# A change to a kernel

A Trainium2 kernel in raw Bass. Each change is traced through the code before it is run; then its result is given, and at the end why.

## The inputs

From the reference program:

~~~python
kernel_name = 'mk_audio_tower_d2_tok_audfeat2048_r4_163c24'
~~~

The reference program's inputs, by name, type and shape:

~~~text
x: float32 [64, 375, 64]
L0_tok_W: float32 [1024, 512]
L0_tok_b: float32 [512]
L0_tok_g1: float32 [1024]
L0_tok_b1: float32 [1024]
L0_tok_g2: float32 [512]
L0_tok_b2: float32 [512]
L0_attn_Wq: float32 [512, 2048]
L0_attn_Wk: float32 [512, 1024]
L0_attn_Wv: float32 [512, 1024]
L0_attn_Wg: float32 [512, 8]
L0_attn_Wc: float32 [2048, 512]
L0_attn_bc: float32 [512]
L0_ffn_gate_w: float32 [16, 512]
L0_ffn_expert_bias: float32 [16]
L0_ffn_w_gate: float32 [16, 256, 512]
L0_ffn_w_up: float32 [16, 256, 512]
L0_ffn_w_down: float32 [16, 512, 256]
L0_ffn_sw_gate: float32 [256, 512]
L0_ffn_sw_up: float32 [256, 512]
L0_ffn_sw_down: float32 [512, 256]
L1_attn_Wq: float32 [512, 512]
L1_attn_Wk: float32 [512, 128]
L1_attn_Wv: float32 [512, 128]
L1_attn_Wo: float32 [512, 512]
L1_ffn_w_gate: float32 [2048, 512]
L1_ffn_w_up: float32 [2048, 512]
L1_ffn_w_down: float32 [512, 2048]
~~~

## The kernel

This version passes the check below. Parts that the changes do not touch are left out, as marked.

~~~python
from contextlib import ExitStack
import numpy as np
import concourse.bass as bass
from concourse import mybir
P = 128
SEQS, SL = 64, 23
T = SEQS * SL
NT = (T + P - 1) // P
TP = NT * P
AT = 4 * SL
CW = 4 * AT
CH = T // CW
DIN, D = 1024, 512
KI, KD = DIN // P, D // P
HEADS, REP, DH = 8, 2, 128
EXP = 16
# ... lines 17 to 22 left out
WS = 256.0
AS = 16.0
MAGIC = 12582912.0
# ... lines 26 to 32 left out
ds = bass.ds
def free(n):
    return n + 1
def ready(n):
    return n + 3
class Order:
    def __init__(self, eng, sem):
        self.eng, self.sem, self.at, self.n = eng, sem, 0, 0
# ... lines 41 to 50 left out
def pipeline(eng, n, steps, order=None, ordered=0):
    lags = max(lag for lag, _ in steps)
    first = lags + lags % 2
    def turn(t):
        for lag, step in steps:
            if 0 <= t - lag < n:
                step(t - lag, (t - lag) % 2, (t - lag) // 2)
    for t in range(first):
        turn(t)
    with eng.Fori(0, (n - first) // 2) as i:
        if order:
            order.enter(i, 2 * ordered)
        for u in range(2):
            for lag, step in steps:
                c = first + u - lag
                step(2 * i + c, c % 2, i + c // 2)
        if order:
            order.leave((n - first) // 2)
    for t in range(n, n + lags):
        turn(t)
def build(nc, t, out):
    ctx = ExitStack()
    with ctx:
        def sb(name, shape, dt=F32):
            return ctx.enter_context(nc.sbuf_tensor(name, shape, dt))
        def sem(name):
            return ctx.enter_context(nc.semaphore(name))
        h = sb("h", [P, NT, D])
        nT = [sb(f"nT_{x}", [P, KD, TP], F16) for x in ("hi", "lo")]
# ... lines 80 to 84 left out
        ident = sb("ident", [P, P])
# ... lines 86 to 95 left out
        gw = [sb(f"gw_{x}", [P, KD, HEADS + EXP], F16) for x in ("hi", "lo")]
        rt_in = sb("rt_in", [P, NT])
        rt_out = sb("rt_out", [P, NT])
        rq_in = sb("rq_in", [P, NT])
        rq_out = sb("rq_out", [P, NT])
# ... lines 101 to 107 stand in the diff
        asum = sb("asum", [P, 3])
        apart = sb("apart", [P, 3])
        wsc = sb("wsc", [P, 3])
        wdq = sb("wdq", [P, 3])
        wq_st = sb("wq_st", [P, 3, 1024])
        big = sb("big", [P, KD, TP])
        hact = [big[:, x, :].bitcast(F16).rearrange("p (i t) -> p i t", i=2) for x in range(2)]
        Sc = [big[:].rearrange("p a b -> p (a b)")[:, x * 16 * AT:(x + 1) * 16 * AT]
              .rearrange("p (h s) -> p h s", h=16) for x in range(4)]
        PT = st_a[:, 0:16 * AT].rearrange("p (h s) -> p h s", h=16)
        flat = big[:].rearrange("p a b -> p (a b)")
        ff = flat[:, 0:2 * FF].rearrange("p (a b) -> p a b", a=2)
        fi = flat[:, 2 * FF:2 * FF + FF // 2].bitcast(BF16)
        xn = flat.rearrange("p (k d) -> p k d", d=D)
        fT = nT[0][:].rearrange("p a b -> p (a b)")[:, 0:2 * FF].bitcast(BF16).rearrange("p (x a b) -> p x a b", x=2, b=P)
        og, sgl = [st_a[:, x * 1024:(x + 1) * 1024].rearrange("p (a b) -> p a b", a=2) for x in range(2)]
        ps = ctx.enter_context(nc.psum_tensor("ps", [P, 8, 512], F32))
        def phase(specs):
            with ExitStack() as c:
                return {n: c.enter_context(nc.sbuf_tensor(n, s, d)) for n, s, d in specs}
        A = phase([("xt", [P, 2, DIN], F32), ("xh", [P, 2, DIN], F32), ("g1", [P, KI], F32), ("g1s", [P, KI], F32),
                   ("b1", [P, KI], F32), ("b1b", [P, KI, P], F32), ("bst", [P, 6, 2, 6], F32), ("mv", [P, 6, 2], F32),
                   ("nb", [P, 6], F32), ("tb", [P, D], F32), ("g2", [P, D], F32), ("b2", [P, D], F32),
                   ("wt_hi", [P, KI, D], F16), ("wt_lo", [P, KI, D], F16), ("z", [P, 2, D], F32),
                   ("xT_hi", [P, 2, KI, P], F16), ("xT_lo", [P, 2, KI, P], F16)])
        B = phase([("lg", [P, HEADS, 16], F32), ("LG", [P, HEADS, 16], F32), ("lt", [P, 3, 128], F32),
                   ("lgh", [P, 16], F32), ("LGh", [P, 16], F32),
                   ("qk", [P, 3, CW], F32), ("v1", [P, 4, DH + 1], F32), ("Dg", [P, 4, AT], F32),
                   ("gt", [P, 4, AT], F32), ("E", [P, 4, AT], F32), ("sq", [P, 2, 2, REP, AT], F32),
# ... lines 137 to 143 stand in the diff
                ("qw", [P, 3, 8192], BF16)]}
            Dm = phase([("sg", [P, 2, CW], F32), ("ht", [P, 2, CW], F32)])
            Fm = phase([("qraw", [P, 5, CW], F32), ("qs", [P, 5, CW], F32), ("qr", [P, 5, CW], F32),
                        ("V1", [P, 4, G4 * HD], F32), ("mx", [P, 4, 16], F32), ("rd", [P, 16], F32)])
            Gm = phase([("jk", [P, D], F32), ("ssq", [P, NT], F32), ("am", [P, NT], F32), ("sm", [P, 3, NT], F32),
                        ("qi", [P, 2, D], BF16), ("qT", [P, KD, TP], BF16), ("dq", [P, NT], F32),
                        ("dqe", [P, 2, 2], F32), ("dqc", [P, 1], F32), ("dqd", [P, 2], F32), ("ssf", [P, 2, NF], F32),
                        ("amf", [P, 2, NF], F32), ("amg", [P, 2], F32), ("ssg", [P, 2], F32), ("smg", [P, 3, 2], F32)])
            qw = DG["qw"]
        consts_in = sem("consts_in")
        rows_in = sem("rows_in")
# ... lines 155 to 160 left out
        passed = sem("passed")
        rx_ask, rz_ask, rh_ask, rc_ask, re_ask, rf_ask, rq_ask, rg_ask = [sem(f"r{x}_ask") for x in "xzhcefqg"]
        rx_done, rz_done, rh_done, rc_done, re_done, rf_done, rq_done, rg_done = [sem(f"r{x}_done") for x in "xzhcefqg"]
        dve_o, act_o, pool_o = sem("dve_o"), sem("act_o"), sem("pool_o")
        gw_hi, gw_lo = sem("gw_hi"), sem("gw_lo")
# ... lines 166 to 172 stand in the diff
        b_pj, b_ev = sem("b_pj"), sem("b_ev")
        b_D, b_g, b_E = sem("b_D"), sem("b_g"), sem("b_E")
        b_sc, b_sq, b_a = sem("b_sc"), sem("b_sq"), sem("b_a")
        b_av, b_yn, b_yt, b_hi, b_lo = [sem(f"b_{x}") for x in ("av", "yn", "yt", "hi", "lo")]
# ... lines 177 to 183 stand in the diff
        pool_z = sem("pool_z")
        t_in, t_done = [sem("t_in0"), sem("t_in1")], sem("t_done")
        f_pj, f_ev, f_sh, f_cos, f_rope = [sem(f"f_{x}") for x in ("pj", "ev", "sh", "cos", "rope")]
        f_sc, f_mx, f_sb, f_ex, f_s, f_pt, f_pe = [sem(f"f_{x}") for x in ("sc", "mx", "sb", "ex", "s", "pt", "pe")]
        f_md = sem("f_md")
        f_av, f_hi, f_lo = [sem(f"f_{x}") for x in ("av", "hi", "lo")]
        w_mm, w_h, w_sq, w_q, w_tr, w_ev = [sem(f"w_{x}") for x in ("mm", "h", "sq", "q", "tr", "ev")]
        w_n, w_am, w_r, x_am = sem("w_n"), sem("w_am"), sem("w_r"), sem("x_am")
        x_gu, x_dq, x_sg, x_t, x_sq, x_q = [sem(f"x_{x}") for x in ("gu", "dq", "sg", "t", "sq", "q")]
        x_tr, x_ev, x_dn, x_og = [sem(f"x_{x}") for x in ("tr", "ev", "dn", "og")]
# ... lines 194 to 196 left out
        def _(sp):
            def unit_a(n):
                sp.dma_start(st_a[:], t["wa"][n]).then_inc(wa_in, 16)
            def unit_b(n):
                sp.dma_start(st_b[:], t["wb"][n]).then_inc(wb_in, 16)
# ... lines 202 to 225 left out
            sp.wait_ge(a_tb, 2)
            unit_a(0)
            with sp.Fori(0, HEADS) as i:
                sp.wait_ge(q_abs, 3 * i + 1)
                for m in range(3):
                    sp.dma_start(wq_st[:, m, :], t["ffq"][m, i]).then_inc(q_in, 16)
                sp.wait_ge(wa_lo, i + 1)
                unit_a(i + 1)
                sp.wait_ge(wb_lo, i + 1)
                unit_b(i + 1)
            with sp.Fori(HEADS, UNITS - 1) as i:
                sp.wait_ge(wa_lo, i + 1)
                unit_a(i + 1)
                sp.wait_ge(wb_lo, i + 1)
                unit_b(i + 1)
            sp.wait_ge(wa_lo, UNITS)
            sp.dma_start(st_a[:], t["wo"]).then_inc(wa_in, 16)
# ... lines 243 to 253 stand in the diff
        @block.gpsimd
        def _(pool):
# ... lines 256 to 258 left out
            def root(ask, n, src, dst, done):
                pool.wait_ge(ask, n + 1)
                nc.gpsimd.tensor_tensor(dst, src, neg_half[:, 0:src.shape[1]], ALU.pow).then_inc(done, 1)
# ... lines 262 to 264 left out
            def affine(k, p, half):
                pool.wait_ge(a_zn, k + 1)
                nc.gpsimd.tensor_tensor(A["z"][:, p, :], A["z"][:, p, :], A["g2"][:], ALU.mult).then_inc(pool_z, 1)
                pool.wait_ge(pool_z, k + 1)
                pool.sem_inc(passed, 1)
# ... lines 270 to 297 left out
            def cosine(c, j):
                pool.wait_ge(f_sh, 5 * c + j + 1)
                nc.gpsimd.tensor_tensor(Fm["qraw"][:, j, :], Fm["qraw"][:, j, :], cosT[:], ALU.mult).then_inc(f_cos, 1)
            def lower(n, a):
                pool.wait_ge(f_mx, n + 1)
                nc.gpsimd.tensor_tensor(Sc[a][0:AT], Sc[a][0:AT], Fm["mx"][0:AT, a].unsqueeze(2).broadcast_to([AT, 16, AT]),
                                        ALU.subtract).then_inc(f_sb, 1)
            for j in range(5):
                cosine(0, j)
            lower(0, 0)
            lower(1, 1)
            def rotary(i, last):
                for a in range(4):
# ... lines 311 to 320 stand in the diff
            root(rf_ask, 0, rt_in[:], rt_out[:], rf_done)
            root(rq_ask, 0, rq_in[:], rq_out[:], rq_done)
            pipeline(pool, NT, [(0, lambda k, p, half: root(rg_ask, k, rq_in[:, p:p + 1], rq_out[:, p:p + 1], rg_done))])
        @block.scalar
        def _(act):
            act.sem_inc(ln_nr, 2)
            act.sem_inc(b_ev, 2)
# ... lines 328 to 334 stand in the diff
            act.wait_ge(ones_set, 1)
            def split_hi(dst, src, scale, into, sem_out):
                nc.scalar.activation(dst, src, ACT.Copy, scale=scale).then_inc(sem_out, 1)
            def unit_a_hi(n, used=None, count=0):
# ... lines 339 to 341 left out
                nc.scalar.activation(wa[0][:].rearrange("p a b -> p (a b)"), st_a[:], ACT.Copy, scale=WS).then_inc(wa_hi, 1)
            def unit_b_hi(n, used=None, count=0):
                act.wait_ge(wb_in, 16 * (n + 1))
# ... lines 345 to 358 stand in the diff
                                     ps[:, bank, :].rearrange("p (a b) -> p a b", a=KD), ACT.Copy).then_inc(ln_hi, 1)
            for j in range(2):
                act.wait_ge(wt_in, 16 * (j + 1))
                act.wait_ge(a_g1, 1)
                for b in range(4):
                    ins = nc.scalar.activation(A["wt_hi"][:, 4 * j + b, :], st_a[:, b * D:(b + 1) * D], ACT.Identity,
                                               scale=A["g1s"][:, 4 * j + b:4 * j + b + 1])
                ins.then_inc(wt_hi, 1)
            act.wait_ge(consts_in, 144)
            nc.scalar.activation(gw[0][:], gst[:], ACT.Copy, scale=WS).then_inc(gw_hi, 1)
            def tok_high(k, p, half):
                act.wait_ge(a_mm, free(k))
                for j in range(2):
                    act.wait_ge(a_tr, 2 * k + j + 1)
                    nc.scalar.activation(A["xT_hi"][:, p, 4 * j:4 * j + 4, :],
                                         ps[:, j, :].rearrange("p (a b) -> p a b", a=4), ACT.Copy).then_inc(a_hi, 1)
            def x_norm(k, p, half):
                act.wait_ge(a_sx, k + 1)
                nc.scalar.activation(A["xh"][:, p, :], A["xt"][:, p, :], ACT.Identity, bias=A["nb"][:, p:p + 1],
                                     scale=rt_out[:, p:p + 1]).then_inc(a_norm, 1)
            def z_norm(k, p, half):
                act.wait_ge(a_sz, k + 1)
                nc.scalar.activation(A["z"][:, p, :], A["z"][:, p, :], ACT.Identity, bias=A["nb"][:, 2 + p:3 + p],
                                     scale=rt_out[:, 2 + p:3 + p]).then_inc(a_zn, 1)
            def h_norm(k, p, half):
                act.wait_ge(ln_st, k + 1)
                act.wait_ge(ln_tr, free(k))
                nc.scalar.activation(nrm[:, p, :], h[:, ds(k, 1), :].rearrange("p a b -> p (a b)"), ACT.Identity,
                                     bias=A["nb"][:, 4 + p:5 + p], scale=rt_out[:, 4 + p:5 + p]).then_inc(ln_nr, 1)
# ... lines 388 to 396 left out
            with act.Fori(0, HEADS) as i:
                for c in range(CH):
                    g = CH * i + c
                    for j in range(3):
                        act.wait_ge(b_pj, 5 * g + j + 1)
                        nc.scalar.activation(B["qk"][:, j, :], ps[:, (5 * c + j) % 2, 0:CW], ACT.Copy,
                                             scale=1.0 / WS).then_inc(b_ev, 1)
# ... lines 404 to 407 left out
                    nc.scalar.activation(B["v1"][0:AT, :, 0:DH],
                                         ps[0:AT, (5 * c + 4) % 2, :].rearrange("p (a b) -> p a b", a=4), ACT.Copy,
                                         scale=AS / WS).then_inc(b_ev, 1)
                    act.wait_ge(b_g, g + 1)
                    nc.scalar.activation(B["E"][0:AT], B["gt"][0:AT], ACT.Exp).then_inc(b_E, 1)
                    for j in range(2):
                        act.wait_ge(b_sc, 2 * g + j + 1)
                        nc.scalar.activation(B["sq"][0:AT, j].rearrange("p a r t -> p (a r t)"), ps[0:AT, 2 + j, 0:2 * REP * AT],
                                             ACT.Square, scale=float(DH) ** -0.5).then_inc(b_sq, 1)
                    for j in range(2):
                        act.wait_ge(b_yt, 2 * g + j + 1)
                        nc.scalar.activation(oh[:, :, j * 2 * AT:(j + 1) * 2 * AT],
                                             ps[:, 2 + j, 0:CW].rearrange("p (r t) -> p r t", r=REP), ACT.Copy).then_inc(b_hi, 1)
                    if c == 0:
                        for m in range(3):
                            if m == 0:
                                act.wait_ge(q_in, 48 * (i + 1))
                                act.wait_ge(q_sum, i + 1)
                            nc.scalar.activation(wq_st[:, m, :], wq_st[:, m, :], ACT.Abs,
# ... lines 427 to 437 stand in the diff
                                 scale=-1.0 / WS).then_inc(r_exp, 1)
            with act.Fori(0, EXP + 1) as e:
                for r0 in range(8):
# ... lines 441 to 443 left out
                    act.wait_ge(m_t, free(r))
                    nc.scalar.activation(Dm["sg"][:, r0 % 2, :], ps[:, 2 * (r0 % 2), 0:CW], ACT.Silu,
                                         scale=1.0 / WS).then_inc(m_sg, 1)
                    if r0 == 0:
                        act.wait_ge(m_acc, NT * e + 4)
                    act.wait_ge(m_t, ready(r))
                    nc.scalar.activation(hact[0][:, ib, c * CW:(c + 1) * CW], Dm["ht"][:, r0 % 2, :],
                                         ACT.Copy).then_inc(m_hi, 1)
# ... lines 452 to 456 left out
            def moved(c, j, first=False):
                act.wait_ge(f_pj, 6 * c + j + 1)
                if j == 5:
                    if not first:
                        act.wait_ge(f_av, 4 * c + 1)
                    nc.scalar.activation(Fm["V1"][0:AT], ps[0:AT, 7, :].rearrange("p (a d) -> p a d", a=4), ACT.Copy,
                                         scale=AS / WS).then_inc(f_ev, 1)
                else:
                    if not first:
                        act.wait_ge(f_rope, c)
                    nc.scalar.activation(Fm["qraw"][:, j, :], ps[:, 7, 0:CW], ACT.Copy, scale=1.0 / WS).then_inc(f_ev, 1)
            def exponential(n, a):
                act.wait_ge(f_sb, n + 1)
                nc.scalar.activation(Sc[a][0:AT], Sc[a][0:AT], ACT.Exp, scale=float(HD) ** -0.5).then_inc(f_ex, 1)
            for j in range(6):
                moved(0, j, True)
            act.wait_ge(wa_lo, UNITS + 1)
            exponential(0, 0)
            def rotary(i, last):
# ... lines 476 to 486 stand in the diff
                        if g == 0:
# ... lines 488 to 493 stand in the diff
                    nc.scalar.activation(nT[0][:, :, ds(i * CW + a * AT, AT)],
                                         ps[:, 6, 0:CW].rearrange("p (b t) -> p b t", b=KD), ACT.Copy).then_inc(f_hi, 1)
                    if a == 3 and not last:
                        moved(i + 1, 5)
# ... lines 498 to 520 stand in the diff
                    act.wait_ge(x_t, free(4 * k + f))
                    if f == 0:
                        act.wait_ge(x_dq, k + 1)
                    nc.scalar.activation(sgl[:, f % 2, :], ps[:, 2 * (f % 2), :], ACT.Silu,
                                         scale=Gm["dqe"][:, p, 0:1]).then_inc(x_sg, 1)
                def square(f):
                    act.wait_ge(x_t, ready(4 * k + f))
                    act.wait_ge(x_sq, 4 * k + f + 1)
                    nc.scalar.activation(Gm["jk"][:], ff[:, p, f * 512:(f + 1) * 512], ACT.Square,
                                         accum_out=Gm["ssf"][:, p, f:f + 1]).then_inc(x_sq, 1)
# ... lines 531 to 535 left out
            def f_turned(k, p, half):
                act.wait_ge(x_dn, free(k))
                for j in range(2):
# ... lines 539 to 545 stand in the diff
            pe.sem_inc(c_tr, 2)
            pe.sem_inc(f_av, 1)
# ... lines 548 to 553 stand in the diff
                pe.wait_ge(ln_nr, ready(n))
                pe.wait_ge(ln_lo, free(n))
                for b in range(KD):
                    ins = nc.tensor.transpose(ps[:, bank, b * P:(b + 1) * P], nrm[:, p, b * P:(b + 1) * P], ident[:])
                ins.then_inc(ln_tr, 1)
# ... lines 559 to 660 left out
            pe.wait_ge(q_sum, HEADS + 1)
            nc.tensor.matmul(ps[:, 0, 0:3], ones[:], asum[:], start=True, stop=True).then_inc(q_tot, 1)
            def route(k):
                pe.wait_ge(ln_lo, ready(NT + k))
                for b in range(KD):
                    ins = split3(ps[:, 6, ds(k * EXP, EXP)], [nT[x][:, b, ds(k * P, P)] for x in range(2)],
# ... lines 667 to 678 stand in the diff
            ins.then_inc(r_mm, 1)
            with pe.Fori(0, EXP + 1) as e:
                pe.wait_ge(wa_lo, HEADS + e + 1)
                for r0 in range(8):
                    r, c, ib = 8 * e + r0, r0 // 2, r0 % 2
                    pe.wait_ge(m_t, free(r))
# ... lines 685 to 690 left out
                pe.wait_ge(wb_lo, HEADS + e + 1)
                pe.wait_ge(m_pad, 2)
                for k in range(NT):
                    last = min((k * P + P - 1) // CW, CH - 1)
                    pe.wait_ge(m_lo, 8 * e + 2 * last + 2)
# ... lines 696 to 704 left out
            def project(c, j):
                pe.wait_ge(f_ev, 6 * c + j + 1)
                if j == 5:
                    for a in range(4):
                        for b in range(KD):
                            ins = split3(ps[0:AT, 7, a * P:(a + 1) * P], [nT[x][:, b, ds(c * CW + a * AT, AT)] for x in range(2)],
                                         [wkv[x][:, b, P:2 * P] for x in range(2)], b == 0, b == KD - 1)
                else:
                    for b in range(KD):
                        w = [wa[x][:, b, j * P:(j + 1) * P] if j < 4 else wkv[x][:, b, 0:P] for x in range(2)]
                        ins = split3(ps[:, 7, 0:CW], w, [nT[x][:, b, ds(c * CW, CW)] for x in range(2)], b == 0, b == KD - 1)
                ins.then_inc(f_pj, 1)
# ... lines 717 to 734 left out
            def weighted(c, n, a):
                pe.wait_ge(f_lo, n + 1)
                pe.wait_ge(f_ev, 6 * c + 7)
                for g in range(G4):
                    pe.wait_ge(f_pe, ready(4 * n + g))
# ... lines 740 to 746 left out
            def rotary(i, last):
                for a in range(4):
                    n = 4 * i + a
# ... lines 750 to 767 stand in the diff
            rotary(CH - 1, True)
            pe.wait_ge(wa_lo, UNITS + 1)
            def out_rows(k, p, half):
                pe.wait_ge(w_h, free(k))
                for b in range(KD):
                    ins = split3(ps[:, p, :], [nT[x][:, b, ds(k * P, P)] for x in range(2)],
                                 [wo[x][:, b, :] for x in range(2)], b == 0, b == KD - 1)
# ... lines 775 to 788 stand in the diff
                        for b in range(KD):
                            ins = nc.tensor.matmul(ps[:, 2 * (f % 2) + q, :], Gm["qT"][:, b, ds(k * P, P)],
                                                   qw[:, q, b * FF + f * 512:b * FF + (f + 1) * 512],
                                                   start=b == 0, stop=b == KD - 1)
                    ins.then_inc(x_gu, 1)
            def f_turn(k, p, half):
                pe.wait_ge(x_q, k + 1)
                for j in range(2):
                    pe.wait_ge(x_ev, 2 * k + j + 1)
                    for b in range(8):
                        ins = nc.tensor.transpose(ps[:, 4 + j, 64 * b:64 * b + 64].bitcast(BF16),
# ... lines 800 to 815 stand in the diff
            dve.sem_inc(ln_lo, 2)
# ... lines 817 to 819 left out
            dve.sem_inc(c_h, 2)
            dve.sem_inc(q_sum, 1)
            dve.sem_inc(f_md, 1)
# ... lines 823 to 829 stand in the diff
            order = Order(dve, dve_o)
            def split_lo(dst, src, hi, sem_out):
                V.scalar_tensor_tensor(dst, src, WS, hi, ALU.mult, ALU.subtract).then_inc(sem_out, 1)
# ... lines 833 to 838 left out
            def ask(src, scale, eps, dst, sem_out):
# ... lines 840 to 857 stand in the diff
                                nT[0][:, :, ds(k * P, P)], ALU.subtract).then_inc(ln_lo, 1)
            dve.wait_ge(rows_in, 80)
            V.tensor_scalar(A["g1s"][:], A["g1"][:], WS, None, ALU.mult).then_inc(a_g1, 1)
            for b in range(KI):
                ins = V.tensor_scalar(A["b1b"][:, b, :], ones[:], A["b1"][:, b:b + 1], None, ALU.mult)
# ... lines 863 to 937 left out
            with dve.Fori(0, HEADS) as i:
# ... lines 939 to 941 left out
                for c in range(CH):
# ... lines 943 to 958 left out
                    for j in range(2):
# ... lines 960 to 963 left out
                        V.tensor_tensor(B["yn"][0:AT, j], y[:, :, :, 0:DH],
                                        B["rn"][0:AT, j].unsqueeze(3).broadcast_to([AT, 2, REP, DH]), ALU.mult).then_inc(b_yn, 1)
                    for j in range(2):
                        dve.wait_ge(b_hi, 2 * g + j + 1)
                        V.tensor_tensor(B["yT_lo"][:, :, j * 2 * AT:(j + 1) * 2 * AT],
                                        ps[:, 2 + j, 0:CW].rearrange("p (r t) -> p r t", r=REP),
                                        B["yT_hi"][:, :, j * 2 * AT:(j + 1) * 2 * AT], ALU.subtract).then_inc(b_lo, 1)
# ... lines 971 to 976 left out
                order.leave(HEADS)
            dve.wait_ge(q_tot, 1)
            order(V.tensor_scalar(wdq[:], ps[:, 0, 0:3], 1.0 / (D * FF), 1e-5, ALU.mult, ALU.max))
            V.reciprocal(wsc[:], wdq[:]).then_inc(q_scl, 1)
# ... lines 981 to 990 stand in the diff
            order(V.tensor_scalar(sc, E1, 1.0, None, ALU.add))
            order(V.reciprocal(sc, sc))
            order(V.tensor_tensor(sbz, sc, ebias[:].unsqueeze(1).broadcast_to([P, NT, EXP]), ALU.add))
            for k in range(NT):
                ins = V.max(B["m8"][:, k, :], sbz[:, k, :])
# ... lines 996 to 1000 left out
            src, dst = eq, ca
            for s in (1, 2, 4, 8):
                V.tensor_copy(dst[:, :, 0:s], src[:, :, 0:s])
                order(V.tensor_tensor(dst[:, :, s:], src[:, :, s:], src[:, :, 0:EXP - s], ALU.add))
                src, dst = dst, (cb if dst is ca else ca)
# ... lines 1006 to 1018 left out
            with dve.Fori(0, EXP + 1) as e:
# ... lines 1020 to 1022 left out
                for r0 in range(8):
                    r, c, ib = 8 * e + r0, r0 // 2, r0 % 2
                    dve.wait_ge(m_sg, r + 1)
                    V.scalar_tensor_tensor(Dm["ht"][:, r0 % 2, :], ps[:, 2 * (r0 % 2) + 1, 0:CW], AS / WS,
                                           Dm["sg"][:, r0 % 2, :], ALU.mult, ALU.mult).then_inc(m_t, 1)
                    dve.wait_ge(m_hi, r + 1)
                    V.tensor_tensor(hact[1][:, ib, c * CW:(c + 1) * CW], Dm["ht"][:, r0 % 2, :],
                                    hact[0][:, ib, c * CW:(c + 1) * CW], ALU.subtract).then_inc(m_lo, 1)
                unit_a_lo(HEADS + e + 1)
                for k in range(NT):
                    dve.wait_ge(m_dn, NT * e + k + 1)
                    V.scalar_tensor_tensor(h[:, k, :], ps[:, 4 + k % 4, :], cwe[:, k:k + 1], h[:, k, :], ALU.mult,
                                           ALU.add).then_inc(m_acc, 1)
# ... lines 1036 to 1043 stand in the diff
                dve.wait_ge(f_ev, 6 * c + j + 2)
                dve.sem_inc(passed, 1)
                V.stream_shuffle(Fm["qs"][:, j, :], Fm["qraw"][:, j, :],
                                 [(x + HD // 2) % HD for x in range(HD)]).then_inc(f_sh, 1)
                dve.wait_ge(f_sh, 5 * c + j + 1)
                order(V.tensor_tensor(Fm["qs"][:, j, :], Fm["qs"][:, j, :], sinT[:], ALU.mult))
# ... lines 1050 to 1061 left out
            def weights(n, a):
                dve.wait_ge(f_ex, n + 1)
                order(V.tensor_reduce(Fm["rd"][0:AT], Sc[a][0:AT], AX.X, ALU.add))
                order(V.reciprocal(Fm["rd"][0:AT], Fm["rd"][0:AT]))
                V.tensor_tensor(Sc[a][0:AT], Sc[a][0:AT], Fm["rd"][0:AT].unsqueeze(2).broadcast_to([AT, 16, AT]),
                                ALU.mult).then_inc(f_s, 1)
# ... lines 1068 to 1072 left out
            weights(0, 0)
            def rotary(i, last):
                for a in range(4):
                    n = 4 * i + a
# ... lines 1077 to 1087 stand in the diff
                    dve.wait_ge(f_hi, n + 1)
                    cols = ds(i * CW + a * AT, AT)
                    V.tensor_tensor(nT[1][:, :, cols], ps[:, 6, 0:CW].rearrange("p (b t) -> p b t", b=KD),
                                    nT[0][:, :, cols], ALU.subtract).then_inc(f_lo, 1)
            with dve.Fori(0, CH - 1) as i:
                order.enter(i, 5 + 4 * 2)
                rotary(i, False)
                order.leave(CH - 1)
            rotary(CH - 1, True)
# ... lines 1097 to 1110 stand in the diff
                order(V.tensor_scalar(sm[0], sm[0], 1e-5, None, ALU.max))
                order(V.reciprocal(sm[1], sm[0]))
                order(V.scalar_tensor_tensor(sm[2], sm[1], 127.0, root, ALU.mult, ALU.mult))
            dve.wait_ge(w_sq, NT + 1)
            ask(Gm["ssq"][:], 1.0 / D, 1e-6, rq_in[:], rq_ask)
            dve.wait_ge(rq_done, 1)
            sm = [Gm["sm"][:, x, :] for x in range(3)]
            scales(Gm["am"][:], rq_out[:], sm)
            order(V.tensor_scalar(Gm["dq"][:], sm[0], 1.0 / 127.0, None, ALU.mult))
            def quantize(k, p, half):
                src = xn[:, ds(k, 1), :].rearrange("p a b -> p (a b)")
# ... lines 1122 to 1131 stand in the diff
                dve.wait_ge(x_dq, k + 1)
            def product(f):
                def step(k, p, half):
                    dve.wait_ge(x_sg, 4 * k + f + 1)
                    V.scalar_tensor_tensor(ff[:, p, f * 512:(f + 1) * 512], ps[:, 2 * (f % 2) + 1, :],
                                           Gm["dqe"][:, p, 1:2], sgl[:, f % 2, :], ALU.mult, ALU.mult).then_inc(x_t, 1)
                return step
            def chunk_max(f):
                def step(k, p, half):
                    dve.wait_ge(x_t, ready(4 * k + f))
                    V.tensor_reduce(Gm["amf"][:, p, f:f + 1], ff[:, p, f * 512:(f + 1) * 512], AX.X, ALU.max,
                                    apply_absolute_value=True).then_inc(x_am, 1)
                return step
            def ask_root(k, p, half):
# ... lines 1146 to 1150 left out
            def rescale(k, p, half):
# ... lines 1152 to 1154 left out
                order(V.tensor_scalar(Gm["dqd"][:, p:p + 1], g[0], wdq[:, 2:3], 1.0 / 127.0, ALU.mult, ALU.mult))
                order(V.tensor_scalar(ff[:, p, :], ff[:, p, :], g[2], MAGIC, ALU.mult, ALU.add))
            def f_integers(k, p, half):
                dve.wait_ge(x_tr, 2 * k + 2)
                V.tensor_scalar(fi[:], ff[:, p, :], MAGIC, 127.0, ALU.subtract, ALU.min).then_inc(x_q, 1)
# ... lines 1160 to 1170 stand in the diff
    seq = np.arange(AT) // SL
    same = seq[:, None] == seq[None, :]
# ... lines 1173 to 1182 left out
    return dict(ident=np.eye(P, dtype=np.float32), tri=tri, mask=mask, maskT=np.ascontiguousarray(mask.T),
                cos=np.ascontiguousarray(cos[p][:, lane].T), sin=np.ascontiguousarray(sin[p][:, lane].T))
# ... lines 1185 to 1232 left out
~~~

## The check

Each version is built for the chip and then run in the instruction-level simulator with its race detector on. The run must end, and the outputs must be finite and agree with the reference within bounds. A version can fail by a data race, a semaphore race, a deadlock, NaN or inf, wrong values, a read of memory that it has not written, or a refusal by the build. The simulator fills memory that was never written with NaN and refuses most reads of bytes that still belong to an earlier tile.

## Change 1, to the kernel above

~~~diff
--- before.py
+++ after.py
@@ -101,7 +101,6 @@
         neg_half = sb("neg_half", [P, NT])
         bst12 = sb("bst12", [P, NT, 6])
         mv12 = sb("mv12", [P, NT, 2])
-        nb12 = sb("nb12", [P, NT])
         nrm = sb("nrm", [P, 2, D])
         cw = sb("cw", [P, EXP + 1, NT])
         cwe = sb("cwe", [P, NT])
@@ -137,7 +136,7 @@
                    ("a", [P, 2, 2, REP, AT], F32), ("rn", [P, 2, 2, REP], F32),
                    ("yn", [P, 2, 2, REP, DH], F32), ("yT_hi", [P, REP, CW], F16),
                    ("yT_lo", [P, REP, CW], F16),
-                   ("cs", [P, 2, KD, P], F32), ("rt", [P, 8, NT, EXP], F32), ("m8", [P, NT, 8], F32),
+                   ("rt", [P, 8, NT, EXP], F32), ("m8", [P, NT, 8], F32),
                    ("need", [P, NT], F32)])
         with ExitStack() as c:
             DG = {n: c.enter_context(nc.sbuf_tensor(n, s, d)) for n, s, d in [
@@ -166,7 +165,7 @@
         a_norm, a_tr, a_hi, a_lo = sem("a_norm"), sem("a_tr"), sem("a_hi"), sem("a_lo")
         a_sx, a_sz, a_zn, a_row, a_b1, a_tb, a_g1 = [sem(f"a_{x}") for x in ("sx", "sz", "zn", "row", "b1", "tb", "g1")]
         a_mm, a_h = sem("a_mm"), sem("a_h")
-        ln_st, ln_nr, ln_tr = sem("ln_st"), sem("ln_nr"), sem("ln_tr")
+        ln_st, ln_nr, ln_tr, ln_bs = sem("ln_st"), sem("ln_nr"), sem("ln_tr"), sem("ln_bs")
         ln_hi, ln_lo = sem("ln_hi"), sem("ln_lo")
         g_mm, g_e1, g_ln, g_lg, g_cum, g_done = [sem(f"gate_{x}") for x in
                                                 ("mm", "exp", "ln", "log", "cum", "done")]
@@ -177,7 +176,7 @@
         b_wc, b_acc = sem("b_wc"), sem("b_acc")
         acc_set = sem("acc_set")
         q_in, q_abs, q_sum, q_tot, q_scl = [sem(f"q_{x}") for x in ("in", "abs", "sum", "tot", "scl")]
-        c_cp, c_tr, c_h = sem("c_cp"), sem("c_tr"), sem("c_h")
+        c_tr, c_h = sem("c_tr"), sem("c_h")
         r_mm, r_exp, r_done = sem("r_mm"), sem("r_exp"), sem("r_done")
         m_gu, m_sg, m_t, m_hi, m_lo = [sem(f"m_{x}") for x in ("gu", "sg", "t", "hi", "lo")]
         m_dn, m_acc, m_pad = sem("m_dn"), sem("m_acc"), sem("m_pad")
@@ -243,11 +242,11 @@
             with sp.Fori(0, NT // 2 - 1) as i:
                 for p in range(2):
                     k = 2 * i + p
-                    sp.wait_ge(x_og, ready(k))
+                    sp.wait_ge(x_og, k + 2)
                     sp.dma_start(out[ds(k * P, P), :], og[:, p, :]).then_inc(out_st[p], 16)
             for k in (NT - 2, NT - 1):
                 rows = T - k * P if k == NT - 1 else P
-                sp.wait_ge(x_og, ready(k))
+                sp.wait_ge(x_og, k + 2)
                 sp.dma_start(out[k * P:k * P + rows, :], og[0:rows, k % 2, :]).then_inc(out_st[k % 2], 16)
             for p in range(2):
                 sp.wait_ge(out_st[p], 16 * (NT // 2) + 16)
@@ -311,10 +310,14 @@
                     blocks = () if last else ((0, 1, 2), (3, 4), (), ())[a]
                     for j in blocks[0:1]:
                         cosine(i + 1, j)
+                    if a == 1:
+                        for j in blocks[1:]:
+                            cosine(i + 1, j)
                     if not last or a < 2:
                         lower(4 * i + a + 2, (a + 2) % 4)
-                    for j in blocks[1:]:
-                        cosine(i + 1, j)
+                    if a == 0:
+                        for j in blocks[1:]:
+                            cosine(i + 1, j)
             with pool.Fori(0, CH - 1) as i:
                 rotary(i, False)
             rotary(CH - 1, True)
@@ -328,7 +331,7 @@
             act.sem_inc(q_abs, 1)
             act.sem_inc(f_ev, 1)
             act.sem_inc(f_pe, 2)
-            act.sem_inc(w_ev, 2)
+            act.sem_inc(w_ev, 1)
             act.sem_inc(w_sq, 1)
             act.sem_inc(x_sq, 1)
             act.sem_inc(x_ev, 2)
@@ -345,14 +348,8 @@
                 if used is not None:
                     act.wait_ge(used, count)
                 nc.scalar.activation(wb[0][:].rearrange("p a b -> p (a b)"), st_b[:], ACT.Copy, scale=WS).then_inc(wb_hi, 1)
-            def ln_norm(use, k, p):
-                act.wait_ge(ln_tr, free(use * NT + k))
-                nc.scalar.activation(nrm[:, p, :], h[:, ds(k, 1), :].rearrange("p a b -> p (a b)"), ACT.Identity,
-                                     bias=nb12[:, ds(k, 1)], scale=rt_out[:, ds(k, 1)]).then_inc(ln_nr, 1)
             def ln_rows(use):
-                act.wait_ge(ln_st, use + NT)
-                pipeline(act, NT, [(0, lambda k, p, half: ln_norm(use, k, p)),
-                                   (1, lambda k, p, half: ln_high(use * NT + k, k, 4 + p))])
+                pipeline(act, NT, [(0, lambda k, p, half: ln_high(use * NT + k, k, 4 + p))])
             def ln_high(n, k, bank):
                 act.wait_ge(ln_tr, ready(n))
                 nc.scalar.activation(nT[0][:, :, ds(k * P, P)],
@@ -427,11 +424,6 @@
                                                  accum_out=apart[:, m:m + 1]).then_inc(q_abs, 1)
                 unit_a_hi(i + 1, b_pj, 5 * CH * (i + 1))
                 unit_b_hi(i + 1, b_wc, 4 * CH * (i + 1))
-            act.wait_ge(b_acc, 4 * CH * HEADS + 2)
-            def c_copy(k, p, half):
-                act.wait_ge(c_tr, free(k))
-                nc.scalar.activation(B["cs"][:, p], big[:, :, ds(k * P, P)], ACT.Copy).then_inc(c_cp, 1)
-            pipeline(act, NT, [(0, c_copy)])
             ln_rows(1)
             act.wait_ge(r_mm, 1)
             nc.scalar.activation(B["rt"][:, 0], ps[:, 6, 0:NT * EXP].rearrange("p (a b) -> p a b", a=NT), ACT.Exp,
@@ -476,11 +468,7 @@
                 for a in range(4):
                     n = 4 * i + a
                     blocks = () if last else ((0, 1, 2), (3, 4), (), ())[a]
-                    for j in blocks[0:1]:
-                        moved(i + 1, j)
-                    if not last or a < 3:
-                        exponential(n + 1, (a + 1) % 4)
-                    for j in blocks[1:2]:
+                    for j in blocks[0:2]:
                         moved(i + 1, j)
                     for g in range(G4):
                         act.wait_ge(f_pt, 4 * n + g + 1)
@@ -488,6 +476,8 @@
                             act.wait_ge(f_av, n + 1)
                         nc.scalar.activation(PT[0:AT, 4 * g:4 * g + 4, :].rearrange("p a b -> p (a b)"),
                                              ps[0:AT, g % 2, 0:CW], ACT.Copy).then_inc(f_pe, 1)
+                    if not last or a < 3:
+                        exponential(n + 1, (a + 1) % 4)
                     for j in blocks[2:]:
                         moved(i + 1, j)
                     act.wait_ge(f_av, n + 2)
@@ -498,23 +488,17 @@
             with act.Fori(0, CH - 1) as i:
                 rotary(i, False)
             rotary(CH - 1, True)
-            act.wait_ge(ln_st, NT + 3)
-            def f_norm(k, p, half):
-                nc.scalar.activation(xn[:, ds(k, 1), :].rearrange("p a b -> p (a b)"),
-                                     h[:, ds(k, 1), :].rearrange("p a b -> p (a b)"), ACT.Identity,
-                                     bias=nb12[:, ds(k, 1)], scale=rt_out[:, ds(k, 1)]).then_inc(w_n, 1)
             def f_square(k, p, half):
                 act.wait_ge(w_n, k + 1)
                 act.wait_ge(w_sq, k + 1)
                 nc.scalar.activation(Gm["jk"][:], xn[:, ds(k, 1), :].rearrange("p a b -> p (a b)"), ACT.Square,
                                      accum_out=Gm["ssq"][:, ds(k, 1)]).then_inc(w_sq, 1)
             def f_turned_rows(k, p, half):
-                act.wait_ge(w_tr, k + 1)
+                act.wait_ge(w_tr, ready(k))
                 nc.scalar.activation(Gm["qT"][:, :, ds(k * P, P)],
-                                     ps[:, 2 + p, 0:256].bitcast(BF16).rearrange("p (a b) -> p a b", a=KD),
+                                     ps[:, 7, 0:256].bitcast(BF16).rearrange("p (a b) -> p a b", a=KD),
                                      ACT.Copy).then_inc(w_ev, 1)
-            pipeline(act, NT, [(0, f_norm), (1, f_square)])
-            pipeline(act, NT, [(0, f_turned_rows)])
+            pipeline(act, NT, [(0, f_square)])
             def gated(k, p, half):
                 def silu(f):
                     act.wait_ge(x_gu, 4 * k + f + 1)
@@ -539,7 +523,7 @@
                     act.wait_ge(x_tr, 2 * k + j + 3)
                     nc.scalar.activation(fT[:, p, 8 * j:8 * j + 8, :].rearrange("p a b -> p (a b)"),
                                          ps[:, 4 + j, :].bitcast(BF16), ACT.Copy).then_inc(x_ev, 1)
-            pipeline(act, NT, [(0, gated), (1, f_turned)])
+            pipeline(act, NT, [(1, gated), (0, f_turned_rows), (2, f_turned)])
         @block.tensor
         def _(pe):
             pe.sem_inc(ln_tr, 2)
@@ -548,6 +532,7 @@
             pe.sem_inc(a_mm, 2)
             pe.sem_inc(x_tr, 2)
             pe.sem_inc(x_dn, 2)
+            pe.sem_inc(w_tr, 2)
             pe.wait_ge(consts_in, 144)
             pe.wait_ge(ones_set, 1)
             def ln_turn(n, p, bank):
@@ -667,12 +652,13 @@
                                  [gw[x][:, b, HEADS:] for x in range(2)], b == 0, b == KD - 1)
                 return ins
             def c_turn(k, p, half):
-                pe.wait_ge(c_cp, k + 1)
                 pe.wait_ge(c_h, free(k))
                 for b in range(KD):
-                    ins = nc.tensor.transpose(ps[:, 2 + p, b * P:(b + 1) * P], B["cs"][:, p, b, :], ident[:])
+                    ins = nc.tensor.transpose(ps[:, 2 + p, b * P:(b + 1) * P], big[:, b, k * P:(k + 1) * P], ident[:])
                 ins.then_inc(c_tr, 1)
-            pipeline(pe, NT, [(0, c_turn)])
+            pe.wait_ge(b_acc, 4 * CH * HEADS + 2)
+            for k in range(NT):
+                c_turn(k, k % 2, k // 2)
             pipeline(pe, NT, [(0, lambda k, p, half: ln_turn(NT + k, p, 4 + p))])
             for k in range(NT):
                 ins = route(k)
@@ -750,18 +736,13 @@
                     ahead = lambda: scores(i + (a + 2) // 4, n + 2, (a + 2) % 4)
                     if not last and a < 2:
                         project(i + 1, 3 * a)
-                    if a < 2:
+                    if a < 2 or a == 3 and not last:
                         ahead()
-                        if not last:
-                            project(i + 1, 3 * a + 1)
+                    if not last and a < 2:
+                        project(i + 1, 3 * a + 1)
                     turn(n, a)
-                    if not last:
-                        if a == 0:
-                            project(i + 1, 2)
-                        if a >= 2:
-                            ahead()
-                        if a == 3:
-                            project(i + 1, 5)
+                    if not last and a != 1:
+                        [lambda: project(i + 1, 2), None, ahead, lambda: project(i + 1, 5)][a]()
                     weighted(i, n, a)
             with pe.Fori(0, CH - 1) as i:
                 rotary(i, False)
@@ -775,14 +756,15 @@
                 ins.then_inc(w_mm, 1)
             def q_turn(k, p, half):
                 pe.wait_ge(w_q, k + 1)
-                pe.wait_ge(w_ev, free(k))
+                pe.wait_ge(w_ev, k + 1)
                 for b in range(KD):
-                    ins = nc.tensor.transpose(ps[:, 2 + p, 64 * b:64 * b + 64].bitcast(BF16), Gm["qi"][:, p, b * P:(b + 1) * P],
+                    ins = nc.tensor.transpose(ps[:, 7, 64 * b:64 * b + 64].bitcast(BF16), Gm["qi"][:, p, b * P:(b + 1) * P],
                                               identb[:])
                 ins.then_inc(w_tr, 1)
             pipeline(pe, NT, [(0, out_rows)])
-            pipeline(pe, NT, [(0, q_turn)])
             def gate_up(k, fs):
+                if fs[0] == 0:
+                    pe.wait_ge(w_ev, k + 2)
                 for f in fs:
                     pe.wait_ge(x_t, free(4 * k + f))
                     for q in range(2):
@@ -800,16 +782,15 @@
                                                   fi[:, (8 * j + b) * P:(8 * j + b + 1) * P], identb[:])
                     ins.then_inc(x_tr, 1)
             def down(k, p, half):
-                pe.wait_ge(x_og, free(k))
+                pe.wait_ge(x_og, k + 1)
                 pe.wait_ge(x_ev, 2 * k + 4)
                 for b in range(FF // P):
-                    ins = nc.tensor.matmul(ps[:, 6 + p, :], fT[:, p, b, :], qw[:, 2, b * D:(b + 1) * D],
+                    ins = nc.tensor.matmul(ps[:, 6, :], fT[:, p, b, :], qw[:, 2, b * D:(b + 1) * D],
                                            start=b == 0, stop=b == FF // P - 1)
                 ins.then_inc(x_dn, 1)
             pe.wait_ge(t_done, 1)
-            pe.wait_ge(w_ev, NT + 2)
-            pipeline(pe, NT, [(0, lambda k, p, half: gate_up(k, (0, 1))), (2, down),
-                              (0, lambda k, p, half: gate_up(k, (2, 3))), (1, f_turn)])
+            pipeline(pe, NT, [(1, lambda k, p, half: gate_up(k, (0, 1))), (0, q_turn), (3, down),
+                              (1, lambda k, p, half: gate_up(k, (2, 3))), (2, f_turn)])
         @block.vector
         def _(dve):
             V = nc.vector
@@ -823,7 +804,7 @@
             dve.sem_inc(f_lo, 1)
             dve.sem_inc(w_h, 2)
             dve.sem_inc(x_t, 2)
-            dve.sem_inc(x_og, 2)
+            dve.sem_inc(x_og, 1)
             dve.sem_inc(b_acc, 2)
             dve.sem_inc(m_acc, 4)
             dve.wait_ge(ones_set, 2)
@@ -840,18 +821,22 @@
                 V.tensor_scalar(dst, src, scale, eps, ALU.mult, ALU.add).then_inc(sem_out, 1)
             def row(k):
                 return h[:, ds(k, 1), :].rearrange("p a b -> p (a b)")
-            def ln_stats(use, asked, done):
-                dve.sem_inc(passed, 1)
-                for k in range(NT):
-                    ins = V.bn_stats(bst12[:, k, :], h[:, k, :])
-                order(ins)
+            def tile_stats(k, p, half):
+                V.bn_stats(bst12[:, ds(k, 1), :].rearrange("p a b -> p (a b)"), row(k)).then_inc(ln_bs, 1)
+            def deviations(use, asked, done):
+                dve.wait_ge(ln_bs, NT * use)
                 dve.sem_inc(passed, 1)
                 for k in range(NT):
                     ins = V.bn_aggr(mv12[:, k, :], bst12[:, k, :])
                 order(ins)
                 ask(mv12[:, :, 1], 1.0, 1e-5, rt_in[:], asked)
                 dve.wait_ge(done, 1)
-                V.scalar_tensor_tensor(nb12[:], mv12[:, :, 0], -1.0, rt_out[:], ALU.mult, ALU.mult).then_inc(ln_st, 1)
+            def normed(dst, k, sem_out):
+                V.tensor_scalar(dst, row(k), mv12[:, ds(k, 1), 0], rt_out[:, ds(k, 1)], ALU.subtract,
+                                ALU.mult).then_inc(sem_out, 1)
+            def ln_norm(use, k, p):
+                dve.wait_ge(ln_tr, free(use * NT + k))
+                normed(nrm[:, p, :], k, ln_nr)
             def ln_low(n, k, bank):
                 dve.wait_ge(ln_hi, n + 1)
                 V.tensor_tensor(nT[1][:, :, ds(k * P, P)], ps[:, bank, :].rearrange("p (a b) -> p a b", a=KD),
@@ -981,10 +966,13 @@
             def c_add(k, p, half):
                 dve.wait_ge(c_tr, ready(k))
                 V.tensor_tensor(row(k), ps[:, 2 + p, :], row(k), ALU.add).then_inc(c_h, 1)
-            pipeline(dve, NT, [(0, c_add)])
-            dve.wait_ge(c_h, NT + 2)
-            ln_stats(1, rc_ask, rc_done)
-            pipeline(dve, NT, [(0, lambda k, p, half: ln_low(NT + k, k, 4 + p))])
+            def c_stats(k, p, half):
+                dve.wait_ge(c_h, k + 3)
+                dve.sem_inc(passed, 1)
+                tile_stats(k, p, half)
+            pipeline(dve, NT, [(0, c_add), (1, c_stats)])
+            deviations(1, rc_ask, rc_done)
+            pipeline(dve, NT, [(0, lambda k, p, half: ln_norm(1, k, p)), (1, lambda k, p, half: ln_low(NT + k, k, 4 + p))])
             rt = B["rt"]
             E1, sc, sbz, gt_, eq, ca, cb, sel = [rt[:, x] for x in range(8)]
             dve.wait_ge(r_exp, 1)
@@ -1036,8 +1024,12 @@
                 unit_b_lo(HEADS + e + 1)
                 order.leave(EXP + 1)
             dve.wait_ge(m_acc, 4 + NT * (EXP + 1))
-            ln_stats(2, re_ask, re_done)
-            pipeline(dve, NT, [(0, lambda k, p, half: ln_low(2 * NT + k, k, 4 + p))])
+            dve.sem_inc(passed, 1)
+            for k in range(NT):
+                tile_stats(k, k % 2, k // 2)
+            deviations(2, re_ask, re_done)
+            pipeline(dve, NT, [(0, lambda k, p, half: ln_norm(2, k, p)),
+                               (1, lambda k, p, half: ln_low(2 * NT + k, k, 4 + p))])
             dve.wait_ge(wa_hi, UNITS + 1)
             split_lo(wo[1][:].rearrange("p a b -> p (a b)"), st_a[:], wo[0][:].rearrange("p a b -> p (a b)"), wa_lo)
             def rotate(c, j):
@@ -1077,11 +1069,15 @@
                     blocks = () if last else ((0, 1, 2), (3, 4), (), ())[a]
                     for j in blocks[0:1]:
                         rotate(i + 1, j)
-                    if not last or a < 3:
+                    if a == 2:
                         weights(n + 1, (a + 1) % 4)
                     if not last or a < 2:
                         masked(n + 2, (a + 2) % 4)
-                    for j in blocks[1:]:
+                    for j in blocks[1:2]:
+                        rotate(i + 1, j)
+                    if a != 2 and (not last or a < 3):
+                        weights(n + 1, (a + 1) % 4)
+                    for j in blocks[2:]:
                         rotate(i + 1, j)
                     if a == 1 and not last:
                         rotated(i + 1)
@@ -1097,14 +1093,19 @@
             def w_add(k, p, half):
                 dve.wait_ge(w_mm, k + 1)
                 V.scalar_tensor_tensor(row(k), ps[:, p, :], 1.0 / (WS * AS), row(k), ALU.mult, ALU.add).then_inc(w_h, 1)
-            pipeline(dve, NT, [(0, w_add)])
-            dve.wait_ge(w_h, NT + 2)
-            ln_stats(3, rf_ask, rf_done)
+            def w_stats(k, p, half):
+                dve.wait_ge(w_h, k + 3)
+                dve.sem_inc(passed, 1)
+                tile_stats(k, p, half)
+            pipeline(dve, NT, [(0, w_add), (1, w_stats)])
+            deviations(3, rf_ask, rf_done)
+            def f_norm(k, p, half):
+                normed(xn[:, ds(k, 1), :].rearrange("p a b -> p (a b)"), k, w_n)
             def largest(k, p, half):
                 dve.wait_ge(w_n, k + 1)
                 V.tensor_reduce(Gm["am"][:, ds(k, 1)], xn[:, ds(k, 1), :].rearrange("p a b -> p (a b)"), AX.X, ALU.max,
                                 apply_absolute_value=True).then_inc(w_am, 1)
-            pipeline(dve, NT, [(0, largest)])
+            pipeline(dve, NT, [(0, f_norm), (1, largest)])
             dve.wait_ge(w_am, NT)
             def scales(am, root, sm):
                 order(V.tensor_tensor(sm[0], am, root, ALU.mult))
@@ -1122,10 +1123,9 @@
                 V.tensor_scalar(src, src, Gm["sm"][:, 2, ds(k, 1)], MAGIC, ALU.mult, ALU.add).then_inc(w_r, 1)
             def integers(k, p, half):
                 dve.wait_ge(w_r, k + 1)
-                dve.wait_ge(w_ev, free(k))
+                dve.wait_ge(w_tr, free(k))
                 V.tensor_scalar(Gm["qi"][:, p, :], xn[:, ds(k, 1), :].rearrange("p a b -> p (a b)"), MAGIC, 127.0,
                                 ALU.subtract, ALU.min).then_inc(w_q, 1)
-            pipeline(dve, NT, [(0, quantize), (1, integers)])
             def dequantizers(k, p, half):
                 order(V.tensor_copy(Gm["dqc"][:], Gm["dq"][:, ds(k, 1)]))
                 V.tensor_scalar(Gm["dqe"][:, p, :], wdq[:, 0:2], Gm["dqc"][:, 0:1], None, ALU.mult).then_inc(x_dq, 1)
@@ -1160,11 +1160,12 @@
             def finish(k, p, half):
                 dve.wait_ge(x_dn, ready(k))
                 dve.wait_ge(out_st[p], 16 * (half + 1))
-                V.scalar_tensor_tensor(og[:, p, :], ps[:, 6 + p, :], Gm["dqd"][:, p:p + 1], row(k), ALU.mult,
+                V.scalar_tensor_tensor(og[:, p, :], ps[:, 6, :], Gm["dqd"][:, p:p + 1], row(k), ALU.mult,
                                        ALU.add).then_inc(x_og, 1)
-            pipeline(dve, NT, [(0, dequantizers), (0, product(0)), (0, product(1)), (1, rescale), (1, f_integers),
-                               (0, product(2)), (0, chunk_max(0)), (0, chunk_max(1)), (0, product(3)),
-                               (0, chunk_max(2)), (0, chunk_max(3)), (0, ask_root), (2, finish)], order, 1 + 2 + 4 + 2)
+            pipeline(dve, NT, [(0, quantize), (0, integers), (1, dequantizers), (1, product(0)), (1, product(1)), (2, rescale),
+                               (2, f_integers), (1, product(2)), (1, chunk_max(0)), (1, chunk_max(1)), (1, product(3)),
+                               (1, chunk_max(2)), (1, chunk_max(3)), (1, ask_root), (3, finish)],
+                     order, 1 + 2 + 4 + 2)
 _CONSTS = {}
 def constants():
     pos = np.arange(AT) % SL
~~~

### Trace

1. Hunks in order.
 - `nb12`, `cs` and `c_cp` are removed. `ln_bs` is added.
 - SP waits on `x_og` with `k + 2`.
 - Pool, ACT, PE and DVE `rotary` bodies are reordered.
 - `w_ev` starts at 1, `x_og` at 1, `w_tr` at 2.
 - The norm work of uses 1 to 3 moves from ACT to DVE (`normed`, `mv12`, `rt_out`).
 - ACT `c_copy` goes. PE transposes `big` directly into banks 2 and 3.
 - `tile_stats` writes `bst12` per tile.
 - `q_turn` uses bank 7 only, `down` uses bank 6 only.
 - `quantize` and `integers` join the final DVE pipeline at lag 0, and the other steps shift by one. `q_turn` and `f_turned_rows` join the PE and ACT pipelines likewise.

2. Constants. T = 1472, NT = 12, TP = 1536, CH = 4. `qw` has 8192 columns indexed `b * FF + f * 512` with b and f below 4, so FF = 2048. Space shrinks, so no sum is needed.

3. Do `c_cp` or `nb12` leave a dangling reader? Every printed use is removed with them. PE now has `pe.wait_ge(b_acc, 4 * CH * HEADS + 2)` = 130, the value ACT waited for. The operand `big[:, b, k * P:(k + 1) * P]` is a static [128, 128] SBUF slice, legal for PE. `c_h` starts at 2, and `free(k)` = k + 1 means add k-2 is done, so banks 2 and 3 alternate safely. Closed.

4. `c_stats` waits `c_h >= k + 3`, that is 2 plus k + 1 adds: tile k is added. `ln_bs` reaches 12, 24 and 36, matching `NT * use`. The `w_stats` count is the same over `w_h`. `normed` takes two F32 [P, 1] pointer scalars, which VectorE allows at one dtype. `mv12` is covered by `order(ins)` and `rt_out` by `dve.wait_ge(done, 1)`.

5. `ln_nr` now has two incrementing engines. Could a PE wait be met by either? Use 0 ends with ACT at 14, which PE awaits as `ready(11)`. DVE begins at 15 only after `c_tr`, which PE raises later still. The two sets are ordered. `ln_tr free(n)` protects `nrm[:, p]`, because turn n-2 has finished by then.

6. Rotary, middle trip, a = 0, n = 4i.
 - PE runs project 0, scores n+2, project 1, turn n, project 2, weighted.
 - ACT runs moved 0, moved 1, the four copies, exp n+1, moved 2.
 - DVE runs rotate 0, masked n+2, rotate 1, weights n+1, rotate 2.
 - Each DVE wait is met: rotate 1 by moved 1, weights n+1 by the exp after turn n, rotate 2 by moved 2.

 At a = 1, Pool does cosine 3 and 4 and then `lower(n+2)`. That result is needed only by the exp of the next a, and `rotated` comes after rotate 4. At a = 3, PE's early scores n+2 need masked n+1, which DVE did at a = 2. On the last trip DVE does weights for a < 3 and masked for a < 2. No cycle appears on the printed lines.

7. Final counts. `w_tr` starts at 2, so `integers` waiting k + 1 leaves `qi[:, p]` free. `w_ev` starts at 1: `q_turn` waits k + 1, so rows k-1 are copied from bank 7, and `gate_up` waits k + 2, so qT tile k is present. `x_og` starts at 1: `down` waits k + 1, so bank 6 was read by finish k-1, and SP waits k + 2, so finish k is done. These agree.

8. Do the pipelined buffers alias? `flat` is `big`, 6144 fp32 columns. `xn = flat.rearrange("p (k d) -> p k d", d=D)` puts tile k at [512k, 512k + 512). `ff = flat[:, 0:2 * FF]` is [0, 4096), which is xn tiles 0 to 7. `fi = flat[:, 2 * FF:2 * FF + FF // 2]` is [4096, 5120), which is xn tiles 8 and 9. Before the change, `pipeline(dve, NT, [(0, quantize), (1, integers)])` consumed all of xn before any `ff` write. That line is deleted.

9. First trips on DVE.
 - Turn 0: quantize 0, integers 0.
 - Turn 1: quantize 1, integers 1, then product for k = 0 with f = 0 to 3 into `ff[:, 0, :]` = [0, 2048). Its f = 2 part lands on xn tile 2 and its f = 3 part on tile 3, neither yet quantized.
 - Turn 2: `quantize` of tile 2 reads the product and rewrites `ff[:, 0, 1024:1536]` before `rescale` of k = 0 uses it.

 Tiles 0 and 2 are therefore both wrong on every schedule. This part is a value fault. ACT's `square` reads of `ff` would be ordered by whatever `ask_root` waits on, but its lines are left out.

10. Does another engine meet the overlap unordered? PE's `f_turn` reads `fi`. `f_integers` protects that with `dve.wait_ge(x_tr, 2 * k + 2)`. The new overlapping writer is `quantize`, whose body is `src = ...` followed by `V.tensor_scalar(src, src, ...)` with no wait.

 Middle trip: DVE turn 7 does f_integers 5 (raising `x_q`), then products and maxima for k = 6, ask_root 6 and finish 4. Turn 8 opens with quantize 8, writing [4096, 4608), half of `fi`. PE turn 7 runs gate_up 6 (0, 1), q_turn 7, down 4, gate_up 6 (2, 3), and last f_turn 5, reading `fi`.

11. Is there any chain from f_turn 5 to quantize 8? DVE's last product waits `x_sg` for k = 6, f = 3, which follows gate_up (2, 3) and precedes f_turn 5 on PE. `finish` 4 waits `x_dn` of down 4, also before it. `integers` 7 needs q_turn 5 only. ACT's gated 6 precedes f_turned 5. The wait that covers f_turn 5 is `x_tr >= 14` in f_integers 6, later in turn 8 than quantize 8. So nothing printed orders the write with the PE read. Quantize 9 on [4608, 5120) stands the same way against f_turn 6.

12. Could NaN come first? The overwritten fp32 words hold products, magic-rounded numbers or pairs of small bf16 integers. All look finite, so E is unlikely.

13. Weighing. The xn/ff/fi aliasing breaks the version with certainty. The wrong values show only at the final comparison. The DVE write of xn tile 8 over `fi`, unordered with PE's transposes, is met by the race detector during the run. The forecast is a data race, with wrong values as the runner-up.

Verdict before the run: it fails with a data race (chance of passing: 3 in 100).

### Result

The version failed with a data race.

~~~text
RaceCondition: Single-core race (core 0)
WRITE(big) without proper synchronization with prior op READ(big) which is PE instruction #11107, but this WRITE is only synchronized with PE instructions through #11106.
Prior Instruction I-5048 :  PE Matmult wait:S[x_ev]>=R[PE_tmp_5045] out=[dt.bfloat16@ps_set+4096:[[8192, 128], [1, 128]]] in=[dt.bfloat16@identb_set:[[128, 128], [1, 128]], dt.bfloat16@big_set+8192:[[12288, 128], [1, 128]]] start_tensor_calc=True stop_tensor_calc=True is_transpose=True tile_size=(128, 128) tile_position=(0, 0) 
Current Instruction I-7057 : DVE TensorScalarPtr out=[dt.float32@big_set:R[DVE_tmp_7055][[6144, 128], [1, 512]]] in=[dt.float32@big_set:R[DVE_tmp_7055][[6144, 128], [1, 512]], dt.float32@sm_set:R[DVE_tmp_7062][[36, 128], [1, 1]], 12582912] op0=AluOpType.mult reverse0=False op1=AluOpType.add reverse1=False apply_transpose=False is_tensor_scalar_addr=False is_scalar_tensor_tensor=False is_tensor_tensor_scan=False negate_second_output=False  update:S[w_r]++1
~~~

## Trying a fix

Steps 8 to 11 found this: `quantize` (I-7057, which raises `w_r` and writes 512 fp32 columns of `big`) overwrites `fi` while `f_turn` (I-5048, `big_set+8192` in bf16, fp32 column 4096) reads it. A repair must finish all reads of `xn` before `ff` and `fi` reuse `big`, and hold every tile of integers meanwhile.

~~~diff
--- before.py
+++ after.py
@@ -119,4 +119,5 @@
         fi = flat[:, 2 * FF:2 * FF + FF // 2].bitcast(BF16)
         xn = flat.rearrange("p (k d) -> p k d", d=D)
+        qi = nT[1][:].rearrange("p a b -> p (a b)").bitcast(BF16)
         fT = nT[0][:].rearrange("p a b -> p (a b)")[:, 0:2 * FF].bitcast(BF16).rearrange("p (x a b) -> p x a b", x=2, b=P)
         og, sgl = [st_a[:, x * 1024:(x + 1) * 1024].rearrange("p (a b) -> p a b", a=2) for x in range(2)]
@@ -146,5 +147,5 @@
                         ("V1", [P, 4, G4 * HD], F32), ("mx", [P, 4, 16], F32), ("rd", [P, 16], F32)])
             Gm = phase([("jk", [P, D], F32), ("ssq", [P, NT], F32), ("am", [P, NT], F32), ("sm", [P, 3, NT], F32),
-                        ("qi", [P, 2, D], BF16), ("qT", [P, KD, TP], BF16), ("dq", [P, NT], F32),
+                        ("qT", [P, KD, TP], BF16), ("dq", [P, NT], F32),
                         ("dqe", [P, 2, 2], F32), ("dqc", [P, 1], F32), ("dqd", [P, 2], F32), ("ssf", [P, 2, NF], F32),
                         ("amf", [P, 2, NF], F32), ("amg", [P, 2], F32), ("ssg", [P, 2], F32), ("smg", [P, 3, 2], F32)])
@@ -759,5 +760,5 @@
                 pe.wait_ge(w_ev, k + 1)
                 for b in range(KD):
-                    ins = nc.tensor.transpose(ps[:, 7, 64 * b:64 * b + 64].bitcast(BF16), Gm["qi"][:, p, b * P:(b + 1) * P],
+                    ins = nc.tensor.transpose(ps[:, 7, 64 * b:64 * b + 64].bitcast(BF16), qi[:, ds(k * D + b * P, P)],
                                               identb[:])
                 ins.then_inc(w_tr, 1)
@@ -1124,7 +1125,8 @@
             def integers(k, p, half):
                 dve.wait_ge(w_r, k + 1)
-                dve.wait_ge(w_tr, free(k))
-                V.tensor_scalar(Gm["qi"][:, p, :], xn[:, ds(k, 1), :].rearrange("p a b -> p (a b)"), MAGIC, 127.0,
+                V.tensor_scalar(qi[:, ds(k * D, D)], xn[:, ds(k, 1), :].rearrange("p a b -> p (a b)"), MAGIC, 127.0,
                                 ALU.subtract, ALU.min).then_inc(w_q, 1)
+            pipeline(dve, NT, [(0, quantize), (1, integers)])
+            dve.wait_ge(w_q, NT)
             def dequantizers(k, p, half):
                 order(V.tensor_copy(Gm["dqc"][:], Gm["dq"][:, ds(k, 1)]))
@@ -1163,5 +1165,5 @@
                 V.scalar_tensor_tensor(og[:, p, :], ps[:, 6, :], Gm["dqd"][:, p:p + 1], row(k), ALU.mult,
                                        ALU.add).then_inc(x_og, 1)
-            pipeline(dve, NT, [(0, quantize), (0, integers), (1, dequantizers), (1, product(0)), (1, product(1)), (2, rescale),
+            pipeline(dve, NT, [(1, dequantizers), (1, product(0)), (1, product(1)), (2, rescale),
                                (2, f_integers), (1, product(2)), (1, chunk_max(0)), (1, chunk_max(1)), (1, product(3)),
                                (1, chunk_max(2)), (1, chunk_max(3)), (1, ask_root), (3, finish)],
~~~

`xn` is fully consumed before the first product, and `nT[1]` holds exactly NT * D = 6144 two-byte integers; its last readers, `out_rows`, are covered by `w_mm`. `integers` no longer waits on PE, so no cycle arises, while `q_turn` and `f_turned_rows` stay merged. The risks are a transpose whose input offset sits in a register, a left-out use of `nT[1]`, and wrong values that the race hid. These are moderate, so a pass is likely. Chance of passing: 82 in 100.

The patched version passed the check.

The pass confirms that consuming `xn` before the products write `big` removes the race, and that `nT[1]` can hold the integers; the patched version was not run on a chip. It cures the fault but gives up the overlap of `quantize` and `integers` with the final DVE pipeline. "A repair must finish all reads of `xn` before `ff` and `fi` reuse `big`" is too strong: separate storage for them would also do, if SBUF has room for it. The added `w_q` wait was not tested alone.

## Why change 1 failed

The rule that decides the case is that a write must wait for another engine's earlier read of the same bytes; it comes from the message and the code. Before the change, the separate `quantize` and `integers` pipeline ended before any `ff` or `fi` write. A chip would be harmed: the Trainium skill's architecture page calls unsynchronised access by two engines a real hazard, and DVE's own order already spoils xn tile 2.

The trace in hindsight. Steps 8, 10 and 11 decided it: the overlap, then the missing wait between f_turn 5 and quantize 8. One slip: step 10 puts f_integers 5 before the products for k = 6, but the step list runs product(0) and product(1) of k = 6 first and only product(2), product(3) and the maxima after it. The forecast does not depend on that order.

Step 9's second fault, products landing on unquantized xn tiles, is real by the code, but no run shows it; the patched version, quantizing first, does not have it. Steps 5, 6 and 9 rested partly on left-out lines (`ln_turn` of use 0, waits in `scores`, `masked` and `ask_root`), and step 12 on a guess. The patched version keeps the single banks 6 and 7, the reordered `rotary` and the DVE norms, so its pass bears out the trace's finding of no fault there, for the check and not for a chip.

To carry over. When a completed pass is folded into a later pipeline, list every view of the buffer it reads and check two things: no step of that pipeline overwrites the columns of tiles not yet processed, and each write of the folded pass waits for any other engine's earlier reads of the same columns.
